# A change to a kernel

A Trainium2 kernel in raw Bass. Each change is traced through the code before it is run; then its result is given, and at the end why.

## The inputs

From the reference program:

~~~python
kernel_name = 'mk_flamingo_gated_d4_seqx_r4_de1ee5'
~~~

The reference program's inputs, by name, type and shape:

~~~text
x: float32 [8, 256, 256]
ctx_1024: float32 [8, 256, 256]
mask_Bx1xSxS2_ik1: int32 [8, 1, 256, 256]
g_xattn: float32 [4]
g_ffn: float32 [4]
L0_ffn_routing_token: float32 [256]
L0_ffn_light_gamma: float32 [256]
L0_ffn_light_w1: float32 [256, 128]
L0_ffn_light_b1: float32 [128]
L0_ffn_light_w2: float32 [128, 256]
L0_ffn_light_b2: float32 [256]
L0_ffn_heavy_gamma: float32 [256]
L0_ffn_heavy_w1: float32 [256, 1024]
L0_ffn_heavy_b1: float32 [1024]
L0_ffn_heavy_w2: float32 [1024, 256]
L0_ffn_heavy_b2: float32 [256]
L1_xattn_Wq: float32 [256, 256]
L1_xattn_bq: float32 [256]
L1_xattn_Wk: float32 [256, 256]
L1_xattn_bk: float32 [256]
L1_xattn_Wv: float32 [256, 256]
L1_xattn_bv: float32 [256]
L1_xattn_Wo: float32 [256, 256]
L1_xattn_bo: float32 [256]
L1_ffn_Wr: float32 [256, 8]
L1_ffn_W1: float32 [8, 256, 1024]
L1_ffn_b1: float32 [8, 1024]
L1_ffn_W2: float32 [8, 1024, 256]
L1_ffn_b2: float32 [8, 256]
L2_xattn_W_q: float32 [256, 256]
L2_xattn_W_k: float32 [256, 256]
L2_xattn_W_v: float32 [256, 256]
L2_xattn_W_o: float32 [256, 256]
L2_xattn_b_o: float32 [256]
L2_ffn_norm_weight: float32 [256]
L2_ffn_gate_w: float32 [8, 256]
L2_ffn_w1: float32 [8, 512, 256]
L2_ffn_b1: float32 [8, 512]
L2_ffn_w2: float32 [8, 256, 512]
L2_ffn_b2: float32 [8, 256]
L3_xattn_Wq: float32 [256, 256]
L3_xattn_bq: float32 [256]
L3_xattn_Wkv: float32 [256, 512]
L3_xattn_bkv: float32 [512]
L3_xattn_Wo: float32 [256, 256]
L3_xattn_bo: float32 [256]
L3_ffn_w1: float32 [1024, 256]
L3_ffn_conv_w: float32 [1024, 1, 3]
L3_ffn_conv_b: float32 [1024]
L3_ffn_w2: float32 [256, 1024]
~~~

## The kernel

This version passes the check below. Parts that the changes do not touch are left out, as marked.

~~~python
from contextlib import ExitStack
import numpy as np
import concourse.bass as bass
from concourse import mybir
F32 = mybir.dt.float32
F32R = mybir.dt.float32r
BF16 = mybir.dt.bfloat16
I32 = mybir.dt.int32
U32 = mybir.dt.uint32
ALU = mybir.AluOpType
ACT = mybir.ActivationFunctionType
AX = mybir.AxisListType
ds = bass.ds
P = 128
B, S, D = 8, 256, 256
HEADS, DH = 16, 16
T = B * S
TILES = T // P
KC = D // P
GROUPS = T // 512
PAIRS = HEADS // 2
STEPS = B * PAIRS
QUADS = STEPS // 2
LAYERS = 4
EXPERTS = 8
SCALE = 1.0 / DH ** 0.5
LN_EPS = 1e-5
RMS_EPS = 1e-6
STACK = 3 * DH + 1
MAXROW = 3 * DH
SLOTS = 4
KEY, TIMES_V, BACK = 3, 4, 5
PROJ_IN = {1: 32, 2: 64, 3: 96}
MASKED = -2.0 ** 100
MAGIC = 1.5 * 2.0 ** 23
NJ = {0: 9, 1: 8, 2: 4}
NT = 2 * T // P + EXPERTS - 1
RING = 4096
BIAS = D + 8 * P
W0 = KC * 9 * P + 9 * D
FED = {0: T // P, 1: 2 * T // P, 2: 2 * T // P, 3: T // P}
AHEAD = 8
LATE = (AHEAD, T // P + 2, 2 * T // P + 2, NT)
CUTS = 4
SPLITS = 2 * CUTS + EXPERTS - 2
ROUTE = 14
RMS = (1, 5)
BY_GROUP = (0, 4, 6)
RMS_AT = 10
HALVES = (3, 5)
# ... lines 51 to 56 stand in the diff
SILU = (0, 2, 1, "0:2", 3, "2:4", 4, 5, 6, "4:6", 7, "6:8")
COLS = {}
def _columns():
    at = 0
    for name, n in [("gate", 8), ("bq1", 2), ("bk1", 2), ("bq3", 2), ("bk3", 2), ("bv1", 2), ("bv3", 2), ("gamma_l", 2), ("gamma_h", 2),
                    ("b1_0", 9), ("norm_w", 2), ("conv_w", 24), ("conv_b", 8),
                    ("part", 1)]:
        COLS[name] = (at, n)
        at += n
    return at
NCOL = _columns()
def build(nc, io, upto=8):
    ctx = ExitStack()
    with ctx:
        def sb(name, shape, dt=F32, stack=ctx):
            return stack.enter_context(nc.sbuf_tensor(name, shape, dt))
        def sem(name, n=None):
            if n is None:
                return ctx.enter_context(nc.semaphore(name))
            return [ctx.enter_context(nc.semaphore(f"{name}{i}")) for i in range(n)]
        x_res = sb("x_res", [P, TILES, D])
        wide = sb("wide", [P, KC * T])
        xnT = wide[:].rearrange("p (c t) -> p c t", c=KC)
        onat = wide[:].rearrange("p (t d) -> p t d", t=TILES)
        xng = sb("xng", [P, 2, 4, D])
        wproj = sb("wproj", [P, 4, KC, D])
        ident = sb("ident", [P, P])
        bar = sb("bar", [P, P], BF16)
        ones = sb("ones", [P, P])
        nm = sb("nm", [P, 2, P])
        cols = sb("cols", [P, NCOL])
        tg = sb("tg", [P, 8])
        st6 = sb("st6", [P, TILES, 6])
        mv = sb("mv", [P, TILES, 2])
        sml = sb("sml", [P, 12, TILES])
        s1 = sb("s1", [P, TILES])
# ... lines 93 to 101 left out
        tile_e = sb("tile_e", [P, 3, NT])
        table = sb("table", [1, 3, NT], I32)
        upto_e = sb("upto_e", [1, 8], I32)
        gone = sb("gone", [P, 2])
        iotas = sb("iotas", [P, P])
        tri = sb("tri", [P, P])
# ... lines 108 to 112 left out
        wslots = wslot[:].rearrange("p s n -> p (s n)")
# ... lines 114 to 116 left out
        stack = sb("stack", [P, SLOTS, 2, PAIRS, S], F32R, at)
# ... lines 118 to 139 left out
        w0h = sb("w0h", [P, W0], F32R, f0)
        w0l = sb("w0l", [P, W0], F32R, f0)
        x0h = sb("x0h", [P, KC, T], F32R, f0)
        x0l = sb("x0l", [P, KC, T], F32R, f0)
# ... lines 144 to 149 left out
        nT = sb("nT", [P, KC, T], BF16, f3)
# ... lines 151 to 175 left out
        idx = sb("idx", [P, NT], U32, fs)
        late = sb("late", [P, NT - 4 * AHEAD, D], F32, fs)
        fs.close()
        in_row = wide[:, 2048:4096].bitcast(BF16).rearrange("p (j n) -> p j n", n=P)
        def tile_in(i, p):
            if isinstance(i, int) and 2 <= i < AHEAD:
                return wide[:, T - (AHEAD - i) * D:T - (AHEAD - i - 1) * D]
# ... lines 183 to 187 left out
        rest = NT - AHEAD
# ... lines 189 to 202 left out
        yg = wslots.rearrange("p (r d) -> p r d", d=D)
        stage_i = wproj[:].rearrange("p w c n -> p (w c n)").bitcast(I32).rearrange("p (b m n) -> p b m n", b=2, m=2)
        mask_b = wslots[:, 4096:8192].bitcast(BF16).rearrange("p (b m n) -> p b m n", b=B, m=2)
        v_in = wslots[:, 0:4096].rearrange("p (t d) -> p t d", d=D)
# ... lines 207 to 210 left out
        def biases(l, e):
            return bb[:, place(e) * BIAS:place(e) * BIAS + D + NJ[l] * P]
        def ctx_at(g):
            return xnT[:, :, g * 512:(g + 1) * 512]
        xt = nc.dram_tensor("x_tokens", (T, D), F32, kind="Internal").ap()
        ys = nc.dram_tensor("ys_sorted", (NT * P, D), F32, kind="Internal").ap()
        parts = nc.dram_tensor("qk_parts", (2, 2, 2 * DH, PAIRS, T), F32, kind="Internal").ap()
        PS = ctx.enter_context(nc.psum_tensor("PS", [P, 8, 512], F32))
        const_in, later_in = sem("const_in"), sem("later_in")
# ... lines 220 to 229 left out
        qhi_done, qlo_done, v_done = sem("qhi_done"), sem("qlo_done"), sem("v_done")
# ... lines 231 to 235 left out
        sc_mm, exp_done = sem("sc_mm"), sem("exp_done")
# ... lines 237 to 243 left out
        w0_in, w_in, wg_in = sem("w0_in"), sem("w_in", 2), sem("wg_in")
# ... lines 245 to 283 left out
        def fed(l):
            return (yo_done, NT * l) if l in (1, 2) else (y_done[l], FED[l])
# ... lines 286 to 291 left out
        block = ctx.enter_context(nc.Block())
        @block.sync
        def _(sp):
            def load_ctx(g):
                sp.dma_start(ctx_at(g), io["ctxT"][:, g * 512:(g + 1) * 512].rearrange("(c p) t -> p c t", p=P)
                             ).then_inc(ctx_in[g], 16)
            for g in range(GROUPS):
                sp.dma_start(x_res[:, 4 * g:4 * g + 4, :],
                             io["x"][g * 512:(g + 1) * 512, :].rearrange("(t p) d -> p t d", p=P)).then_inc(x_in[g], 16)
                if g == 0:
                    sp.dma_start(ident[:], io["ident"]).then_inc(const_in, 16)
                    sp.dma_start(cols[:], io["cols"]).then_inc(const_in, 16)
                load_ctx(g)
            def store_k(l, g):
                sp.wait_ge(khi_done, GROUPS * l + g + 1)
                sp.wait_ge(klo_done, GROUPS * l + g + 1)
                for r, part in enumerate((k_hi(g), k_lo(g))):
                    sp.dma_start(rows_of(1, r, g), part.bitcast(F32)).then_inc(k_out[g % 2], 16)
            def store_q(l, g):
                sp.wait_ge(qhi_done, GROUPS * l + g + 1)
                sp.wait_ge(qlo_done, GROUPS * l + g + 1)
                for r, part in enumerate((q_hi(g), q_lo(g))):
                    sp.dma_start(rows_of(0, r, g), part.bitcast(F32)).then_inc(q_out[g % 2], 16)
            def load_ternary():
                sp.wait_ge(y_done[2], 24)
                sp.dma_start(wslot[:, 0, 0:2048].rearrange("p (c h) -> p c h", c=KC),
                             io["W1_3"].rearrange("(c p) h -> p c h", p=P)).then_inc(w0_in, 16)
                sp.dma_start(wslot[:, 1, 0:2048].rearrange("p (j d) -> p j d", d=D),
                             io["W2_3"].rearrange("(j p) d -> p j d", p=P)).then_inc(w0_in, 16)
            def load_proj(l):
                sp.wait_ge(xo_done[l - 1], B)
                sp.dma_start(wproj[:], io[f"wproj_{l}"].rearrange("w (c p) n -> p w c n", p=P)
                             ).then_inc(wproj_in, 16)
                sp.dma_start(bob[:], io[f"bo_{l}"]).then_inc(wproj_in, 16)
            for l in lo_l:
                if l in (1, 2):
                    if l == 2:
                        sp.wait_ge(lg_mm, GROUPS)
                    sp.dma_start(wg[:], io[f"wg_{l}"].rearrange("(c p) e -> p c e", p=P)).then_inc(wg_in, 16)
                if l == 0:
                    def load_mask(b):
                        for m, name in enumerate(("mask", "maskT")):
                            sp.dma_start(stage_i[:, b % 2, m].rearrange("p (a n) -> p a n", a=2),
                                         io[name][b * S:(b + 1) * S, :].rearrange("(a p) n -> p a n", p=P)
                                         ).then_inc(mask_in[b % 2], 16)
                    for b in range(2):
                        load_mask(b)
                if l == 0:
                    def load_v(g):
                        sp.dma_start(v_in[:, 4 * g:4 * g + 4, :],
                                     io["ctx"][g * 512:(g + 1) * 512, :].rearrange("(t p) d -> p t d", p=P)).then_inc(x_in[g], 16)
                    for g in range(GROUPS):
                        if g == 2:
                            load_v(0)
                            sp.wait_ge(mask_done, 1)
                            load_mask(2)
                        store_k(0, g)
                        store_q(0, g)
                    sp.wait_ge(mask_done, 2)
                    load_mask(3)
                    for g in range(1, GROUPS):
                        load_v(g)
                elif l == 1:
                    for g in range(GROUPS):
                        store_k(l, g)
                    for g in range(GROUPS):
                        store_q(l, g)
                else:
                    for g in range(GROUPS):
                        store_k(l, g)
                    if l == 3:
                        load_ternary()
                    for g in range(GROUPS):
                        store_q(l, g)
                if l == 0:
                    for b in range(4, B):
# ... lines 368 to 382 stand in the diff
                    sp.wait_ge(xo_done[0], B)
                    sp.dma_start(b2b[:], io["b2_0"]).then_inc(later_in, 16)
# ... lines 385 to 390 stand in the diff
                        sp.wait_ge(xn_ready, GROUPS * (2 * l + 1) + g + 1)
                        sp.dma_start(xt[g * 512:(g + 1) * 512, :].rearrange("(t p) d -> p t d", p=P), xn_slot(2 * l + 1, g)
                                     ).then_inc(xt_out, 16)
                    n0 = NT * (l - 1)
                    def load_tile(i, p):
                        sp.wait_ge(xg_mm, n0 + i - AHEAD + 1 if i < AHEAD + 2 else n0 + i - 1)
                        sp.dma_start(xg[:, p], home(i)).then_inc(xg_in[p], 16)
                    def store_tile(i, p):
                        sp.wait_ge(yo_done, n0 + i + 1)
                        sp.dma_start(ys[P * i:P * (i + 1), :], yo[:, p]).then_inc(ys_out[p], 16)
                    for i in range(AHEAD - 3):
                        store_tile(i, i % 2)
                    for i in range(AHEAD, NT):
                        if i in LATE:
                            n = LATE.index(i)
                            sp.wait_ge(late_in[n], 16 * (LATE[n + 1] - i) * l)
                        load_tile(i, i % 2)
                        if 0 <= i - 2 * AHEAD - 2 < GROUPS:
                            load_ctx(i - 2 * AHEAD - 2)
                        store_tile(i - 3, (i - 3) % 2)
                    load_proj(l + 1)
                    for i in range(NT - 3, NT):
                        store_tile(i, i % 2)
            if upto == 8:
                for g in range(GROUPS):
                    sp.wait_ge(y_done[3], 4 * (g + 1))
                    sp.dma_start(io["out"].rearrange("(t p) d -> p t d", p=P)[:, 4 * g:4 * g + 4, :],
                                 x_res[:, 4 * g:4 * g + 4, :]).then_inc(out_done, 16)
                sp.wait_ge(out_done, 16 * GROUPS)
            else:
                if upto % 2:
                    sp.wait_ge(xo_done[upto // 2], OUT[upto // 2])
                else:
                    sp.wait_ge(*ln_ready(upto // 2, upto))
                sp.dma_start(io["out"].rearrange("(t p) d -> p t d", p=P), x_res[:]).then_inc(out_done, 16)
                sp.wait_ge(out_done, 16)
        @block.gpsimd
        def _(pool):
# ... lines 429 to 433 left out
            def load_expert(l, e):
                slot, h = e % 2, NJ[l] * P
                nc.gpsimd.dma_start(w_raw(e)[:, 0:KC * h].rearrange("p (c h) -> p c h", c=KC),
                                    io[f"W1_{l}"][e * D:(e + 1) * D, :].rearrange("(c p) h -> p c h", p=P)
                                    ).then_inc(w_in[slot], 16)
                nc.gpsimd.dma_start(w_raw(e)[:, KC * h:2 * KC * h].rearrange("p (j d) -> p j d", d=D),
                                    io[f"W2_{l}"][e * h:(e + 1) * h, :].rearrange("(j p) d -> p j d", p=P)
                                    ).then_inc(w_in[slot], 16)
            def load_stack(l, b, at):
                of, h = (1, 0)[at // 2], at % 2
                if at == 0 and b >= SLOTS:
                    pool.wait_ge(sc_mm, 2 * STEPS * l + 2 * PAIRS * (b - SLOTS + 1))
# ... lines 446 to 448 left out
                if at == 0 and b < SLOTS:
                    nc.gpsimd.dma_start(stack[MAXROW:MAXROW + 65:64, b % SLOTS, 1].rearrange("p c n -> p (c n)"),
                                        io["ones_rows"]).then_inc(stack_in[b % SLOTS], 16)
# ... lines 452 to 466 left out
                nc.gpsimd.tensor_tensor(x, x, bob[:].unsqueeze(1).broadcast_to([P, 2, D]), ALU.add).then_inc(bias_added, 1)
            def put_rows(l, n):
                j, c, b = QUADS * l + n, 2 * n % PAIRS, 2 * n // PAIRS
                pool.wait_ge(mt_done, j + 1)
                nc.gpsimd.dma_start(stack[MAXROW:MAXROW + 65:64, b % SLOTS, 0, c:c + 2, :].rearrange("p c n -> p (c n)"),
                                    mt[:, j % 4, :]).then_inc(row_in[j % 4], 16)
            for l in lo_l:
                if l:
                    pool.wait_ge(*fed(l - 1))
                    pad_v()
                if l in (1, 2) and ffn(l):
                    if l == 1:
                        pool.wait_ge(y_mm[0], GROUPS * NJ[0])
                        pool.wait_ge(sc_mm, 2 * STEPS)
                    else:
                        pool.wait_ge(y_done[1], FED[1])
                    for e in range(2):
                        load_expert(l, e)
                if l == 0:
                    def make_mask(b):
                        pool.wait_ge(mask_in[b % 2], 32 * (b // 2 + 1))
                        nc.gpsimd.tensor_scalar(mask_b[:, b], stage_i[:, b % 2], 0.0, MASKED, ALU.is_equal, ALU.mult
                                                ).then_inc(mask_done, 1)
                    def take_v(g):
                        pool.wait_ge(x_in[g], 32)
                        nc.gpsimd.tensor_copy(v_heads(4 * g, 4)[:, :, :, 0:DH],
                                              v_in[:, 4 * g:4 * g + 4, :].rearrange("p t (h d) -> p t h d", d=DH)
                                              ).then_inc(v_done, 1)
                    make_mask(0)
                    for at in range(4):
                        load_stack(0, 0, at)
                    make_mask(1)
                else:
                    for at in range(4):
                        load_stack(l, 0, at)
                for at in range(3):
# ... lines 503 to 518 stand in the diff
                        for tap in range(3):
# ... lines 520 to 526 stand in the diff
                                                ).then_inc(w0_scaled, 1)
                        nc.gpsimd.tensor_scalar(w1[:, c, P:], w1[:, c, P:], col("gamma_h", c), None, ALU.mult
                                                ).then_inc(w0_scaled, 1)
                    for w in range(2):
                        pool.wait_ge(w0h_done, w + 1)
# ... lines 532 to 538 stand in the diff
                    pool.wait_ge(bias_scaled, 2)
                    pool.wait_ge(xn_ready, 2 * GROUPS)
                    for g in range(GROUPS):
                        x = x_res[:, 4 * g:4 * g + 4, :]
                        nc.gpsimd.tensor_tensor(x, x, b2b[:, 0, :].unsqueeze(1).broadcast_to([P, 4, D]), ALU.add
                                                ).then_inc(bias_added, 1)
                if l in (1, 2) and ffn(l):
                    n = 2 * KC * NJ[l] * P
                    def load_biases(e):
                        nc.gpsimd.dma_start(biases(l, e), io[f"b_{l}"][e * P:(e + 1) * P, :]).then_inc(bias_in, 16)
                    def split(e):
                        slot = e % 2
                        w, wh, wl = w_raw(e)[:, 0:n], w_hi(e)[:, 0:n], w_lo(e)[:, 0:n]
                        pool.wait_ge(w_in[slot], 32 * (EXPERTS // 2 * (l - 1) + e // 2 + 1))
                        nc.gpsimd.tensor_tensor(wh, w, zero[:].broadcast_to([P, n]), ALU.add).then_inc(split_hi, 1)
                        pool.wait_ge(split_hi, SPLITS * (l - 1) + 2 * CUTS + e - 1)
                        pool.wait_ge(bias_in, 16 * (EXPERTS * (l - 1) + e + 1))
                        nc.gpsimd.tensor_tensor(wl, w, wh.bitcast(F32), ALU.subtract).then_inc(split_done, 1)
                    def fetch(e):
                        if e == 2:
                            pool.wait_ge(split_done, EXPERTS * (l - 1) + 2)
                        else:
                            pool.wait_ge(tiles_done, pool.value_load(upto_e[0:1, e - 3:e - 2], min_val=1, max_val=2 * NT + 2))
                            nc.gpsimd.tensor_tensor(gone[:, 0:1], zero[:], zero[:], ALU.add)
                        load_expert(l, e)
                        if e > 2:
                            load_biases(e)
                    def gather(i, into):
                        return nc.gpsimd.indirect_dma_start(into, None, xt, bass.IndirectOffsetOnAxis(idx[:, i:i + 1], 0))
                    def gather_late(n):
                        for i in range(LATE[n], LATE[n + 1]):
                            gather(i, home(i)).then_inc(late_in[n], 16)
                    pool.wait_ge(xo_done[l], B)
                    for e in range(2):
                        load_biases(e)
                    pool.wait_ge(xt_out, 16 * GROUPS * l)
# ... lines 575 to 593 left out
                    for p in range(2):
                        pool.wait_ge(ys_out[p], 16 * ((NT + 1 - p) // 2) * l)
                    for k in range(FED[l]):
                        if k >= 8:
                            pool.wait_ge(y_done[l], added(k - 8))
                        nc.gpsimd.indirect_dma_start(yg[:, k, :], None, ys,
# ... lines 600 to 602 left out
        def _(pe):
# ... lines 604 to 617 left out
            def keys_values(l, g):
# ... lines 619 to 630 left out
                if g:
                    pe.wait_ge(v_done, GROUPS * l + g)
# ... lines 633 to 638 left out
            def queries(l, g):
# ... lines 640 to 643 left out
                if at == 4:
                    pe.wait_ge(v_done, GROUPS * (l + 1))
# ... lines 646 to 681 left out
            def attend(l):
                for n in range(QUADS + BACK):
                    k = n - KEY
# ... lines 685 to 699 left out
            def scores_nat(l, t):
                s, b, c = STEPS * l + t, t // PAIRS, t % PAIRS
                if t == 0:
                    pe.wait_ge(qlo_done, GROUPS * (l + 1))
                    pe.wait_ge(klo_done, GROUPS * (l + 1))
                    if l:
                        pe.wait_ge(v_done, GROUPS * (l + 1))
                if c == 0:
                    loads = sum(x % SLOTS == b % SLOTS for x in range(B)) * l + b // SLOTS + 1
# ... lines 709 to 712 left out
                for qt in range(2):
                    for h in range(2):
                        rows = slice(64 * h, 64 * h + MAXROW)
# ... lines 716 to 728 left out
            def scores_key(l, t):
                s, b, c = STEPS * l + t, t // PAIRS, t % PAIRS
# ... lines 731 to 735 left out
                for kt in range(2):
                    for h in range(2):
                        rows = slice(64 * h, 64 * h + STACK)
                        mm = pe.matmul(PS[:, 3 + (2 * t + h) % 3, kt * S:(kt + 1) * S], kk[rows, kt * P:(kt + 1) * P],
                                       q[rows], start=(l > 0 or kt == 0), stop=(l > 0), skip_group_check=(l == 0))
                        if l and kt:
                            mm.then_inc(sc_mm, 1)
            def mask_key(t):
                if t % PAIRS == 0:
                    pe.wait_ge(mask_done, t // PAIRS + 1)
                for h in range(2):
                    pe.matmul(PS[:, 3 + (2 * t + h) % 3, :], bar[:], mask_b[:, t // PAIRS, 1], start=False,
                              stop=True, skip_group_check=True).then_inc(sc_mm, 1)
            def times_v(l, n):
                j, b = QUADS * l + n, 2 * n // PAIRS
                pe.wait_ge(exp_done, 4 * j + 4)
                if l == 0 and n % (QUADS // GROUPS) == 0:
                    pe.wait_ge(v_done, n // (QUADS // GROUPS) + 1)
                if n == 0:
                    if l:
                        pe.wait_ge(v_done, GROUPS * (l + 1))
# ... lines 757 to 760 left out
                for kt in range(2):
                    for strip in range(4):
                        t, h = 2 * n + strip // 2, strip % 2
                        head = 2 * (t % PAIRS) + h
# ... lines 765 to 777 left out
            def out_transposes(l, b):
                b0, p = B * (l - 1) + b, b % 2
                pe.wait_ge(o_done, QUADS * l + QUADS // B * (b + 1))
# ... lines 781 to 787 left out
            def out_project(l, b):
                b0, p = B * (l - 1) + b, b % 2
# ... lines 790 to 815 left out
            w0 = lambda w: (w[:, 0:KC * NJ[0] * P].rearrange("p (c h) -> p c h", c=KC),
                            w[:, KC * NJ[0] * P:].rearrange("p (j d) -> p j d", d=D))
            def hidden(n, j):
                q = NJ[0] * n + j
# ... lines 820 to 824 left out
                at, cut = slice(n * 512, (n + 1) * 512), slice(j * P, (j + 1) * P)
# ... lines 826 to 831 left out
            def outputs(n, j):
                nj, p = NJ[0], n % 2
# ... lines 834 to 841 left out
                for t in range(4):
                    o = PS[:, 2 * p + t // 2, (t % 2) * D:(t % 2 + 1) * D]
                    at = slice(t * P, (t + 1) * P)
# ... lines 845 to 849 left out
            def feed():
                todo = [(n, j) for n in range(GROUPS) for j in range(NJ[0])]
# ... lines 852 to 854 left out
                for at, (n, j) in enumerate(todo):
# ... lines 856 to 858 left out
            def sparse(l):
                nj = NJ[l]
                nh = nj // 4
                n0, h0 = NT * (l - 1), NT * (NJ[1] // 4) * (l - 1)
# ... lines 863 to 866 left out
                def a(i, p, turn):
# ... lines 868 to 872 left out
                    else:
                        n = ((NT + 1) // 2 if p == 0 else NT // 2) - AHEAD // 2
# ... lines 875 to 915 left out
                pe.matmul(PS[:, 7, 0:P], tri[:], every, start=True, stop=True).then_inc(pos_mm, 1)
# ... lines 917 to 938 left out
                def turn(i):
                    d(i - 1)
                    if i < NT:
                        offs[i] = ring(i)
                        b(i, i % 4, offs[i])
                    if i + 1 < NT:
                        a(i + 1, (i + 1) % 2, (i + 1) // 2 + 1)
                    e(i - 1, (i - 1) % 4, offs[i - 1])
                for i in range(1, NT + 1):
# ... lines 948 to 952 left out
            def quantised():
# ... lines 954 to 964 left out
                def conv(g, *cs):
                    two = lambda ap: ap.rearrange("p (b t) -> p b t", b=2)
                    for c in cs if g < GROUPS else ():
                        j = CONV_PE.index(c)
# ... lines 969 to 972 left out
                        if m >= 2:
                            last = CONV_PE[(m - 2) % len(CONV_PE)]
                            pe.wait_ge(silu_done, len(SILU) * ((m - 2) // len(CONV_PE)) + SILU.index(last) + 1)
# ... lines 976 to 1013 left out
            for l in lo_l:
# ... lines 1015 to 1017 left out
                if l:
                    out_transposes(l, 0)
                    for b in range(B):
                        if b + 1 < B:
# ... lines 1022 to 1030 left out
                if l in (1, 2):
# ... lines 1032 to 1036 left out
                    pe.wait_ge(xo_done[l], B)
# ... lines 1038 to 1045 left out
                if l:
                    pe.wait_ge(xo_done[l], B)
# ... lines 1048 to 1060 left out
        def _(act):
# ... lines 1062 to 1069 left out
            def half_roots(u, h):
                at, k = slice(8 * h, 8 * h + 8), HALF[u] * h
# ... lines 1072 to 1090 left out
            def values(l, g):
# ... lines 1092 to 1095 left out
                ins.then_inc(v_done, 1)
# ... lines 1097 to 1160 left out
            def exps(l, t):
                s = STEPS * l + t
                j = s // 2
                for h in range(2):
                    act.wait_ge(sc_mm, 2 * s + h + 1)
# ... lines 1166 to 1181 left out
            def attend(l):
                for n in range(QUADS + TIMES_V):
                    k = n - KEY
# ... lines 1185 to 1192 left out
            def take_oT(l, b):
                b0 = B * (l - 1) + b
# ... lines 1195 to 1197 left out
                for kc in range(KC):
                    at = slice(kc * 256, (kc + 1) * 256)
# ... lines 1200 to 1202 left out
            def split_high(l, e, q):
                n, slot = 2 * KC * NJ[l] * P // CUTS, e % 2
                at = slice(q * n, (q + 1) * n)
# ... lines 1206 to 1228 left out
            def feed():
                nj = NJ[0]
# ... lines 1231 to 1240 left out
            def sparse(l):
                nh = NJ[l] // 4
                n0, h0 = NT * (l - 1), NT * (NJ[1] // 4) * (l - 1)
# ... lines 1244 to 1278 left out
                def turn(i):
                    d(i - 1)
                    if i + 1 < NT:
                        pre(i + 1, (i + 1) % 2)
                    if i < NT:
                        b(i, i % 2)
                    if i + 1 < NT:
                        a(i + 1, (i + 1) % 2)
                for i in range(1, NT + 1):
                    turn(i)
            def quantised():
# ... lines 1290 to 1293 left out
                def silu(g, *cs):
                    for c in cs:
                        a = act3[:, g % 2, c, :]
                        if c in CONV_PE:
                            m = len(CONV_PE) * g + CONV_PE.index(c)
                            act.wait_ge(cv_mm, m + 1)
                            nc.scalar.activation(a, PS[:, 6 + m % 2, :], ACT.Silu, bias=col("conv_b", c)).then_inc(silu_done, 1)
                        else:
                            act.wait_ge(cv_done, len(CONV_DVE) * g + CONV_DVE.index(c) + 1)
                            nc.scalar.activation(a, a, ACT.Silu).then_inc(silu_done, 1)
                def sizes(g, c):
                    if c == 0 and g:
                        act.wait_ge(q3_p, Q3P * (g - 1) + 4)
                    act.wait_ge(silu_done, len(SILU) * g + SILU.index(f"{c}:{c + 2}"))
                    nc.scalar.activation(size[:, c:c + 2], act3[:, g % 2, c:c + 2], ACT.Abs).then_inc(silu_done, 1)
                def integers(g):
                    for h in range(2):
                        act.wait_ge(q3_p, Q3P * g + 11 + h)
                        if g:
                            act.wait_ge(y_mm[3], 2 * g - 1 + h)
                        at = slice(h * 256, (h + 1) * 256)
                        nc.scalar.activation(n2[:, :, at], act3[:, g % 2, :, at], ACT.Identity, bias=-MAGIC).then_inc(n2_done, 1)
                for g in range(GROUPS + 1):
                    if g < GROUPS:
                        silu(g, 0)
                        middle(g, 1)
                        silu(g, 2, 1)
                        middle(g, 6)
                        sizes(g, 0)
                        middle(g, 7)
                        silu(g, 3)
                    if g:
                        integers(g - 1)
                    if g < GROUPS:
                        sizes(g, 2)
                        silu(g, 4, 5, 6)
                        sizes(g, 4)
                        silu(g, 7)
                        sizes(g, 6)
            for l in lo_l:
                project(l)
                attend(l)
                if l:
                    for b in range(B):
                        take_oT(l, b)
                        if l in (1, 2) and ffn(l):
                            if b == 6:
                                half_roots(2 * l + 1, 0)
                            split_high(l, b // CUTS, b % CUTS)
                if not ffn(l):
                    continue
# ... lines 1345 to 1351 stand in the diff
                        nc.scalar.activation(w0h[:, at], wslots[:, at], ACT.Identity).then_inc(w0h_done, 1)
                        if w == 0:
                            roots(u)
                elif l == 3:
                    for w, of in enumerate((w1q, w2q)):
                        act.wait_ge(q3_v, 6 + w)
                        nc.scalar.activation(of.rearrange("p c h -> p (c h)"), wslot[:, w, 0:2048], ACT.Identity, bias=-MAGIC
                                             ).then_inc(bc_done, 1)
                    roots(u)
                    act.wait_ge(ln_v[u], 8)
                    for g in range(GROUPS):
                        for t in range(4 * g, 4 * g + 4):
                            ins = nc.scalar.activation(xn_slot(u, g)[:, t % 4, :], x_res[:, t, :], ACT.Identity,
                                                       scale=sml[:, 8, t:t + 1], bias=sml[:, 9, t:t + 1])
                        ins.then_inc(ln_a, 1)
                if l == 3:
                    for g in range(GROUPS):
                        act.wait_ge(row_mm, g + 1)
                        nc.scalar.activation(bcast[:, g, :], PS[:, 4 + g, :], ACT.Identity).then_inc(bc_done, 1)
                if l in (1, 2):
                    norm(l, 0)
                    norm(l, 1)
                    half_roots(u, 1)
                    logits(l, 0)
                    logits(l, 1)
                    norm(l, 2)
                    norm(l, 3)
                    logits(l, 2)
                    logits(l, 3)
                else:
                    for g in range(GROUPS):
                        norm(l, g)
                if l == 0:
                    feed()
                elif l < 3:
                    act.wait_ge(route_v[l], ROUTE)
# ... lines 1388 to 1394 left out
        def _(dve):
# ... lines 1396 to 1425 left out
            def half_variances(u, h):
                at, k = slice(8 * h, 8 * h + 8), HALF[u] * h
# ... lines 1428 to 1589 left out
            def maximum(l, t, h):
# ... lines 1591 to 1596 left out
                if l == 0:
                    b = t // PAIRS
                    if t % PAIRS == 0:
                        dve.wait_ge(mask_done, b + 1)
                    for qt in range(2):
                        row = slice(qt * S, (qt + 1) * S)
# ... lines 1603 to 1615 left out
            def divide(l, n):
                j, b = QUADS * l + n, 2 * n // PAIRS
                dve.wait_ge(rc_done, j + 1)
                at = 64 * (2 * n % PAIRS // 2)
# ... lines 1620 to 1641 left out
            def add_out(l, more):
                for b in range(B):
                    dve.wait_ge(wo_mm, B * (l - 1) + b + 1)
                    dve.wait_ge(bias_added, GROUPS + B * (l - 1) + b + 1)
# ... lines 1646 to 1655 left out
                            half_scales(2 * l + 1, 0)
                        if b < CUTS + 3:
                            layernorm(l, 2 * l + 1, b - CUTS - 1)
                    if b:
                        dve.wait_ge(xo_done[l], b)
                        for t in range(2):
                            stats(2 * l + 1, 2 * b - 2 + t)
                    if halved and b == CUTS:
                        half_variances(2 * l + 1, 0)
                dve.wait_ge(xo_done[l], B)
                for t in range(2):
                    stats(2 * l + 1, 2 * B - 2 + t)
            def split_low(l, e, q):
                n = 2 * KC * NJ[l] * P // CUTS
                at = slice(q * n, (q + 1) * n)
                dve.wait_ge(split_hi, SPLITS * (l - 1) + CUTS * e + q + 1)
                ins = nc.vector.tensor_tensor(w_lo(e)[:, at], w_raw(e)[:, at], w_hi(e)[:, at].bitcast(F32), ALU.subtract)
                if q == CUTS - 1:
                    ins.then_inc(split_done, 1)
            def ternary():
                w1f, w2f = wslot[:, 0, 0:2048], wslot[:, 1, 0:2048]
                ts = nc.vector.tensor_scalar
                steps = [
                    lambda: nc.vector.tensor_scalar(q3[:, 2:4], PS[:, 7, 0:2], 1.0 / (H3 * D), 1e-5, ALU.mult, ALU.max),
                    lambda: nc.vector.reciprocal(q3[:, 4:6], q3[:, 2:4]),
                    lambda: ts(w1f, w1f, q3[:, 4:5], 1.0, ALU.mult, ALU.min),
                    lambda: ts(w2f, w2f, q3[:, 5:6], 1.0, ALU.mult, ALU.min),
                    lambda: ts(w1f, w1f, -1.0, MAGIC, ALU.max, ALU.add),
                    lambda: ts(w2f, w2f, -1.0, MAGIC, ALU.max, ALU.add),
                    lambda: ts(q3[:, 6:7], q3[:, 3:4], tg[:, 7:8], None, ALU.mult),
                ]
                def run(n):
                    if n == 0:
                        dve.wait_ge(q3_mm, 1)
                    else:
                        dve.wait_ge(q3_v, n + 1)
# ... lines 1692 to 1698 stand in the diff
            def add_out0(b):
                dve.wait_ge(o_done, QUADS // B * b + QUADS // B)
                x = x_res[:, ds(2 * b, 2), :].rearrange("p t d -> p (t d)")
                nc.vector.scalar_tensor_tensor(x, wide[:, ds(2 * D * b, 2 * D)], tg[:, 0:1], x, ALU.mult, ALU.add
                                               ).then_inc(xo_done[0], 1)
            def stats_out0(b):
                dve.wait_ge(xo_done[0], b + 1)
                for t in range(2):
                    nc.vector.bn_stats(st6[:, ds(2 * b + t, 1), :].rearrange("p t n -> p (t n)"),
                                       x_res[:, ds(2 * b + t, 1), :].rearrange("p t d -> p (t d)")).then_inc(ln_s, 1)
            def residual_scales():
                gate, n = tg[:, 6:7], 2 * HALF[5]
                nc.vector.tensor_scalar(sml[:, 7, :], sml[:, 8, :], gate, 1.0, ALU.mult, ALU.add).then_inc(ln_v[5], 1)
                nc.vector.tensor_scalar(sml[:, 6, :], sml[:, 8, :], gate, None, ALU.mult).then_inc(ln_v[5], 1)
                dve.wait_ge(ln_v[5], n + 2)
                nc.vector.scalar_tensor_tensor(sml[:, 9, :], mv[:, :, 0], -1.0, sml[:, 6, :], ALU.mult, ALU.mult
                                               ).then_inc(ln_v[5], 1)
            def route(l):
                k = 0
                def then(ins):
                    nonlocal k
                    k = k + 1
                    ins.then_inc(route_v[l], 1)
                    dve.wait_ge(route_v[l], k)
                for g in range(GROUPS):
                    if l == 2 and g == 2:
                        residual_scales()
                    dve.wait_ge(lgn_mm, GROUPS * (l - 1) + g + 1)
                    ts = range(4 * g, 4 * g + 4)
                    then(nc.vector.tensor_copy(lgs[:, 4 * g:4 * g + 4].rearrange("p t e -> p (t e)"), PS[:, 4 + g % 3, 0:32]))
                    for t in ts:
                        ins = nc.vector.max(mx8[:, t, :], lgs[:, t, :])
                    then(ins)
                    for t in ts:
                        ins = nc.vector.max_index(ix8[:, t, :], mx8[:, t, :], lgs[:, t, :])
                    then(ins)
# ... lines 1735 to 1737 left out
            def plan(l):
# ... lines 1739 to 1745 left out
                if l == 1:
                    dve.wait_ge(later_in, 64)
                for m in range(2):
                    nc.vector.tensor_tensor(eq[:, m], iotas[:, 0:8].unsqueeze(1).broadcast_to([P, TILES, 8]),
# ... lines 1750 to 1790 left out
                tt(in_tile, iotas[:, 0:AHEAD].unsqueeze(1).broadcast_to([P, n, AHEAD]),
                   join(tile_of[:]).unsqueeze(2).broadcast_to([P, n, AHEAD]), ALU.is_equal)
                then(tt(in_row[:], iotas[:].unsqueeze(1).broadcast_to([P, n, P]),
                        join(row_of[:]).unsqueeze(2).broadcast_to([P, n, P]), ALU.is_equal))
                ts(ids[:, :, 0:AHEAD], in_tile, col("part"), None, ALU.mult)
                for m in range(2):
                    at = slice(m * TILES, (m + 1) * TILES)
                    ins = tt(ids[:, at, AHEAD:], in_tile[:, at, :], iotas[:, 0:TILES].unsqueeze(2).broadcast_to([P, TILES, AHEAD]),
# ... lines 1799 to 1809 left out
                then(tt(ids_late[:, :, 0:rest], iotas[:, AHEAD:NT].unsqueeze(1).broadcast_to([P, n, rest]),
                        join(tile_of[:]).unsqueeze(2).broadcast_to([P, n, rest]), ALU.is_equal))
                for m in range(2):
                    at = slice(m * TILES, (m + 1) * TILES)
                    ins = tt(ids_late[:, at, rest:], ids_late[:, at, 0:rest],
                             iotas[:, 0:TILES].unsqueeze(2).broadcast_to([P, TILES, rest]), ALU.mult)
                then(ins)
                ts(ids_late[:, :, 0:rest], ids_late[:, :, 0:rest], col("part"), None, ALU.mult).then_inc(hot_done, 1)
                for e in range(8):
                    if e == 0:
                        then(ts(tile_e[:, 0, :], iotas[:, 0:NT], escan[:, es, 0:1], None, ALU.is_ge))
                    else:
                        then(nc.vector.scalar_tensor_tensor(tile_e[:, e % 2, :], iotas[:, 0:NT], escan[:, es, e:e + 1],
# ... lines 1823 to 1831 left out
                ts(upto_e[:], upto[0:1], 1.0 + (NT + 1) * (l - 1), None, ALU.add).then_inc(tables, 1)
# ... lines 1833 to 1836 left out
            def sparse(l):
                nh = NJ[l] // 4
                n0, h0 = NT * (l - 1), NT * (NJ[1] // 4) * (l - 1)
                t0 = (NT + 1) * (l - 1) + 1
# ... lines 1841 to 1854 left out
                def d(i):
                    for h in range(nh):
                        dve.wait_ge(hh_done, h0 + nh * i + h + 1)
                        at = slice(4 * h, 4 * h + 4)
# ... lines 1859 to 1861 left out
                def e(i, p, turn):
                    dve.wait_ge(tiles_done, t0 + i + 1)
                    before = ((NT + 1) // 2 if p == 0 else NT // 2) * (l - 1) + turn - 1
# ... lines 1865 to 1874 left out
                def turn(i):
                    d(i - 1)
                    if i + 1 < NT:
                        a(i + 1, (i + 1) % 2)
                    e(i - 1, (i - 1) % 2, (i - 1) // 2 + 1)
                    if i < NT:
                        pre(i)
                for i in range(1, NT + 1):
# ... lines 1883 to 1912 left out
            def feed():
                for n in range(GROUPS):
                    for j in range(NJ[0]):
                        q = NJ[0] * n + j
# ... lines 1917 to 1930 left out
            def add_feed(n):
                dve.wait_ge(y_mm[0], NJ[0] * (n + 1))
# ... lines 1933 to 1937 left out
            def quantised():
# ... lines 1939 to 1949 left out
                def taps(g, *cs):
# ... lines 1951 to 1953 left out
                    for c in cs:
                        n = len(CONV_DVE) * g + CONV_DVE.index(c)
# ... lines 1956 to 1959 left out
                    for c in cs:
                        n = len(CONV_DVE) * g + CONV_DVE.index(c)
# ... lines 1962 to 1983 left out
                for g in range(GROUPS):
                    q = lambda n: q3g[:, g % 2, n, :]
                    a = act3[:, g % 2]
                    dve.wait_ge(silu_done, len(SILU) * g + SILU.index("2:4") + 1)
                    then(nc.vector.tensor_tensor(size[:, 0:2], size[:, 0:2], size[:, 2:4], ALU.max))
                    dve.wait_ge(silu_done, len(SILU) * g + SILU.index("4:6") + 1)
                    then(nc.vector.tensor_tensor(size[:, 0:2], size[:, 0:2], size[:, 4:6], ALU.max))
                    dve.wait_ge(silu_done, len(SILU) * g + SILU.index("6:8") + 1)
# ... lines 1992 to 2002 left out
                    for h in range(2):
                        at = slice(h * 256, (h + 1) * 256)
                        nc.vector.tensor_tensor(a[:, :, at], a[:, :, at], PS[:, 3, at].unsqueeze(1).broadcast_to([P, NJ3, 256]),
                                                ALU.mult).then_inc(q3_p, 1)
                    for h in range(2):
                        at = slice(h * 256, (h + 1) * 256)
# ... lines 2009 to 2017 left out
            for l in lo_l:
                project(l)
                attend(l)
                if l == 0:
                    add_out0(B - 1)
                    stats_out0(B - 1)
# ... lines 2024 to 2037 left out
                elif l == 0:
                    layernorm(l, u, 0)
                    for g in range(GROUPS):
# ... lines 2041 to 2043 left out
                        at = slice(g * 512, (g + 1) * 512)
# ... lines 2045 to 2055 left out
def constants():
    return {"ones_rows": np.ones((2, PAIRS * S), np.float32), "ident": np.eye(P, dtype=np.float32),
            "tri": np.triu(np.ones((P, P), np.float32), 1),
            "iotas": np.ascontiguousarray(np.broadcast_to(np.arange(P, dtype=np.float32), (P, P)))}
def layout(a):
    c = np.ascontiguousarray
    columns = lambda v: v.reshape(-1, P).T
# ... lines 2063 to 2065 left out
    by_row = np.arange(D).reshape(PAIRS, 2, DH).transpose(1, 2, 0).ravel()
# ... lines 2067 to 2075 left out
        np.arange(P, dtype=np.float32).reshape(P, 1),
    ]
    ctx = a["ctx_1024"].reshape(T, D)
    mask = a["mask_Bx1xSxS2_ik1"].reshape(B, S, S)
    out = constants()
    out.update({
        "x": c(a["x"].reshape(T, D)), "ctx": c(ctx), "ctxT": c(ctx.T[by_row]),
        "mask": c(mask.reshape(T, S)), "maskT": c(mask.transpose(0, 2, 1).reshape(T, S)),
        "cols": c(np.concatenate(table, axis=1)),
        "wproj_1": proj(*(a[f"L1_xattn_W{n}"].T for n in "qkvo")),
# ... lines 2086 to 2089 left out
        "W1_0": c(np.concatenate([a["L0_ffn_light_w1"], a["L0_ffn_heavy_w1"]], axis=1)),
        "W2_0": c(np.concatenate([a["L0_ffn_light_w2"], a["L0_ffn_heavy_w2"]], axis=0)),
# ... lines 2092 to 2097 left out
        "wg_2": c(a["L2_ffn_gate_w"].T),
        "W1_3": c(a["L3_ffn_w1"].T), "W2_3": c(a["L3_ffn_w2"].T),
    })
    return out
def kernel(**inputs):
# ... lines 2103 to 2106 left out
    io = {name: nc.dram_tensor(name + "_dram", a.shape, mybir.dt.from_np(a.dtype), kind="ExternalInput").ap()
          for name, a in arrays.items()}
    io["out"] = nc.dram_tensor("out_dram", (T, D), F32, kind="ExternalOutput").ap()
    build(nc, io)
    got = run_bass_kernel_spmd(nc, [{name + "_dram": a for name, a in arrays.items()}], core_ids=[0])
    return got.results[0]["out_dram"].reshape(B, S, D)
~~~

## The check

Each version is built for the chip and then run in the instruction-level simulator with its race detector on. The run must end, and the outputs must be finite and agree with the reference within bounds. A version can fail by a data race, a semaphore race, a deadlock, NaN or inf, wrong values, a read of memory that it has not written, or a refusal by the build. The simulator fills memory that was never written with NaN and refuses most reads of bytes that still belong to an earlier tile. The race detector takes semaphore waits and drains, with what follows from them, as order. Queue order serves between TensorE's matmuls and transposes, except in the row-tile case below; on another engine it does not order a compute instruction's write after an earlier compute instruction's read, whatever the distance. It also counts as data races, when nothing orders them, two engines on one PSUM bank and 32-partition quadrant, reads included; two matmuls from different row tiles of one tiling mode into one bank and quadrant; and two Pool instructions in which different Q7 cores both read or both write the same 16 partitions, the cores being counted from each operand's start partition. A wait on an engine's compute instruction covers its earlier compute instructions. Most reads of SBUF or PSUM bytes last written under another tensor's name are refused, padding included.

## Change 1, to the kernel above

~~~diff
--- before.py
+++ after.py
@@ -51,6 +51,9 @@
 HALF = {3: 7, 5: 16}
 OUT = {0: B, 1: B, 2: B, 3: B}
 Q3P = 12
+V_STEPS = (0, 6, 13, 20)
+MASK_STEPS = (2, 4, 8, 11, 15, 18)
+W0_STEPS = (17, 18, 19, 20, 22, 23, 24)
 H3 = 1024
 NJ3 = H3 // P
 CONV_PE, CONV_DVE = (0, 2, 3, 4, 5), (1, 6, 7)
@@ -368,15 +371,21 @@
                         sp.wait_ge(mask_done, b - 1)
                         load_mask(b)
                 if l == 0:
-                    sp.wait_ge(v_done, GROUPS)
-                    sp.dma_start(wslots[:, 0:KC * NJ[0] * P].rearrange("p (c h) -> p c h", c=KC),
-                                 io["W1_0"].rearrange("(c p) h -> p c h", p=P)).then_inc(w0_in, 16)
-                    sp.wait_ge(sc_mm, 2 * PAIRS)
-                    sp.dma_start(wslots[:, KC * NJ[0] * P:W0].rearrange("p (j d) -> p j d", d=D),
-                                 io["W2_0"].rearrange("(j p) d -> p j d", p=P)).then_inc(w0_in, 16)
-                    sp.dma_start(ys[2 * T:], io["ctx"][0:NT * P - 2 * T, :]).then_inc(later_in, 16)
-                    sp.dma_start(tri[:], io["tri"]).then_inc(later_in, 16)
-                    sp.dma_start(iotas[:], io["iotas"]).then_inc(later_in, 16)
+                    w1 = wslots[:, 0:KC * NJ[0] * P].rearrange("p (c h) -> p c h", c=KC)
+                    w2 = wslots[:, KC * NJ[0] * P:W0].rearrange("p (j d) -> p j d", d=D)
+                    for k, n in enumerate(W0_STEPS):
+                        if k == 0:
+                            sp.wait_ge(v_done, GROUPS - 1)
+                        if k == 4:
+                            sp.wait_ge(v_done, GROUPS)
+                        sp.wait_ge(sc_mm, 4 * (n - KEY))
+                        if k < 4:
+                            h = slice(k % 2 * W0 // 8, (k % 2 + 1) * W0 // 8)
+                            sp.dma_start(w1[:, k // 2, h], io["W1_0"][k // 2 * P:(k // 2 + 1) * P, h]).then_inc(w0_in, 16)
+                        else:
+                            j = 3 * (k - 4)
+                            sp.dma_start(w2[:, j:j + 3, :],
+                                         io["W2_0"][j * P:(j + 3) * P, :].rearrange("(j p) d -> p j d", p=P)).then_inc(w0_in, 16)
                 if not ffn(l):
                     continue
                 if l == 0:
@@ -385,6 +394,9 @@
                     for g in range(GROUPS):
                         load_ctx(g)
                     load_proj(1)
+                    sp.dma_start(ys[2 * T:], io["ctx"][0:NT * P - 2 * T, :]).then_inc(later_in, 16)
+                    sp.dma_start(tri[:], io["tri"]).then_inc(later_in, 16)
+                    sp.dma_start(iotas[:], io["iotas"]).then_inc(later_in, 16)
                 if l in (1, 2):
                     sp.wait_ge(xo_done[l], B)
                     for g in range(GROUPS):
@@ -503,16 +515,16 @@
                     load_stack(l, 1, at)
                 for n in range(QUADS):
                     put_rows(l, n)
-                    if l == 0 and n % 5 == 0 and n // 5 < GROUPS:
-                        take_v(n // 5)
-                    if l == 0 and n % 3 == 1 and n // 3 + 2 < B:
-                        make_mask(n // 3 + 2)
                     if l and n == 3:
                         scale_bo(l)
                     if l and 4 <= n < 4 + B:
                         add_bo(l, n - 4)
                     if (n + 7) // 4 < B:
                         load_stack(l, (n + 7) // 4, (n + 3) % 4)
+                    if l == 0 and n in V_STEPS:
+                        take_v(V_STEPS.index(n))
+                    if l == 0 and n in MASK_STEPS:
+                        make_mask(2 + MASK_STEPS.index(n))
                 if l == 3 and ffn(3):
                     pool.wait_ge(o_done, QUADS * 4)
                     for j, c in enumerate(CONV_PE):
@@ -520,7 +532,7 @@
                             nc.gpsimd.tensor_scalar(diag(j, tap), ident[:], col("conv_w", tap * NJ3 + c), None, ALU.mult
                                                     ).then_inc(diag_done, 1)
                 if l == 0 and ffn(0):
-                    pool.wait_ge(w0_in, 32)
+                    pool.wait_ge(w0_in, 16 * len(W0_STEPS))
                     w1 = wslots[:, 0:KC * NJ[0] * P].rearrange("p (c h) -> p c h", c=KC)
                     for c in range(KC):
                         nc.gpsimd.tensor_scalar(w1[:, c, 0:P], w1[:, c, 0:P], col("gamma_l", c), None, ALU.mult
@@ -532,7 +544,7 @@
                         at = slice(w * W0 // 2, (w + 1) * W0 // 2)
                         nc.gpsimd.tensor_tensor(w0l[:, at], wslots[:, at], w0h[:, at].bitcast(F32), ALU.subtract
                                                 ).then_inc(w0l_done, 1)
-                    pool.wait_ge(later_in, 64)
+                    pool.wait_ge(later_in, 16)
                     nc.gpsimd.tensor_tensor(b2b[:, 0, :], b2b[:, 0, :], b2b[:, 1, :], ALU.add).then_inc(bias_scaled, 1)
                     pool.wait_ge(bias_scaled, 1)
                     nc.gpsimd.tensor_scalar(b2b[:, 0, :], b2b[:, 0, :], tg[:, 4:5], None, ALU.mult).then_inc(bias_scaled, 1)
@@ -1345,7 +1357,7 @@
                 u = 2 * l + 1
                 if l == 0:
                     act.wait_ge(w0_scaled, 4)
-                    act.wait_ge(w0_in, 32)
+                    act.wait_ge(w0_in, 16 * len(W0_STEPS))
                     act.wait_ge(o_done, QUADS)
                     for w in range(2):
                         at = slice(w * W0 // 2, (w + 1) * W0 // 2)
@@ -1692,7 +1704,7 @@
                     steps[n]().then_inc(q3_v, 1)
                 return [lambda n=n: run(n) for n in range(len(steps))]
             def ternary_sums():
-                dve.wait_ge(w0_in, 64)
+                dve.wait_ge(w0_in, 16 * (len(W0_STEPS) + 2))
                 nc.vector.tensor_reduce(q3[:, 0:1], wslot[:, 0, 0:2048], AX.X, ALU.add, apply_absolute_value=True)
                 nc.vector.tensor_reduce(q3[:, 1:2], wslot[:, 1, 0:2048], AX.X, ALU.add, apply_absolute_value=True
                                         ).then_inc(q3_v, 1)
~~~

### Trace

1. The diff in order:
- Constants: `V_STEPS`, `MASK_STEPS`, `W0_STEPS` (7 entries).
- SP, layer 0: two W0 loads become seven into `wslots`, with waits on `v_done` and `sc_mm` and increments of `w0_in`. The `ys`, `tri` and `iotas` loads on `later_in` leave this place.
- SP after `load_proj(1)`: those three loads reappear.
- Pool loop: `take_v` and `make_mask` get other steps and follow `load_stack`.
- Pool: `w0_in` wait 32 becomes 112. Pool: `later_in` wait 64 becomes 16.
- ACT: `w0_in` 32 becomes 112. DVE: `w0_in` 64 becomes 144.

2. Shapes of the seven loads. `W0 = 2*9*128 + 9*256 = 4608`. `w1` is `wslots[:, 0:2304]`, viewed as 2 x 1152; `w2` is `wslots[:, 2304:4608]`, viewed as 9 x 256. `W0 // 8` is 576. So k=0 writes columns 0:576, k=1 576:1152, k=2 1152:1728, k=3 1728:2304. The source rows are 0:128 for k=0,1 and 128:256 for k=2,3. For k=4,5,6, j is 0,3,6 and the columns are 2304:3072, 3072:3840, 3840:4608. Every column is written once and both sides have equal shapes. Closed.

3. Is old data overwritten while still read? `v_in` is `wslots[:, 0:4096]`, with group g at 1024g. `w1` touches groups 0, 1 and 2, and `sp.wait_ge(v_done, GROUPS - 1)` asks for 3, meaning the first three `take_v` calls. The loads of `w2` touch groups 2 and 3, and k=4 waits for 4. In layer 0 `take_v` runs in order on Pool, and a wait on such a compute instruction covers that engine's earlier compute instructions. `take_v` itself waits on `x_in[g]` at 32, the total of the two loads into that group, so the old DMA write is ordered too. Closed.

4. What of the masks? `mask_b` batch b sits at 4096+512b. Only k=6 reaches it, in 4096:4608, which is batch 0. Its wait is `sc_mm >= 4*(24-3) = 84`, while batch 0's `mask_key` calls end at 16. DVE's use of mask 0 in `maximum` leads to the rows that `put_rows` writes and the key scores take up, though that chain is partly in omitted lines. The removed wait asked for 16, and 84 is stronger. PE delivers `2*STEPS = 128` in layer 0, so every asked value (56 up to 84) exists. Closed as far as printed.

5. Can the new Pool timing deadlock? Quad n belongs to batch n//4, and `put_rows(0, n)` waits for `mt_done`. Masks 2 to 7 are made at n=2,4,8,11,15,18 and are first needed for quads 8,12,16,20,24,28. Each is earlier than its need. On the load side, `load_mask(7)` waits for `mask_done` 6, met at n=11, ahead of `make_mask(7)` at 18. SP reaches the W0 waits only after that load, and those waits block no mask.

6. The values: `take_v` falls at n=0,6,13,20. `times_v(0, n)` waits at n=0,8,16,24 for `v_done` 1,2,3,4. Each take comes at a Pool step below the quad that needs it.
The `load_stack` now ahead of it waits, at n=9, 13, 17 and 21, for `sc_mm` 16, 32, 48 and 64. These mean key quads up to 3, 7, 11 and 15. With `times_v` trailing by about one quad, they need at most values for quads below 15, so `v_done` 2, which is met at n=6. No cycle shows.

7. `w0_in`: seven loads give 112. Both layer-0 waits ask for the full 112, so no subset can meet them. `load_ternary` first waits for `y_done[2]` at 24, well after layer 0, then adds two loads, giving 144, and DVE asks `16 * (7 + 2) = 144`. Closed.

8. `later_in`: does 16 still mean that `b2b` has landed? The printed SP order is `sp.wait_ge(xo_done[0], B)`, then `sp.dma_start(b2b[:], io["b2_0"]).then_inc(later_in, 16)`, four `load_ctx`, `load_proj(1)`, then `ys`, `tri` and `iotas`, each `.then_inc(later_in, 16)`.
`load_ctx` contains no wait. `load_proj(1)` has only `sp.wait_ge(xo_done[0], B)`, which SP has already passed. So SP never waits for the `b2b` load to finish before issuing the other three.

9. Four DMAs, 64 units in all, are then in flight on one semaphore, and Pool does `pool.wait_ge(later_in, 16)`. The units may be, for instance, 15 from `b2b` and one from `ys`, or all 16 from `tri`. The Trainium skill's DMA page states that two DMAs in flight sharing a semaphore can pass a wait before the earlier has landed, and that completion is not FIFO per issuing engine. Issue order therefore does not save the wait. The old 64 was the full total and admitted no such mix.

10. Could Pool's wait be ordered before the later three increments? SP issues them without any wait on Pool after `xo_done[0]`. `bias_scaled` and `bias_added`, which follow the wait, gate nothing on SP before `tri` and `iotas`. Could the wait instead come after `b2b` by another path? Pool's preceding waits, such as `w0h_done`, come from ACT and Pool work on `wslots`, none of which depends on `b2b`. The suspicion stands: different increments can meet the wait. The following Pool `tensor_tensor` on `b2b[:, 0, :]` and `b2b[:, 1, :]` then lacks a proven order after its load as well.

11. Remaining readers of the moved loads: in layer 1 `plan` does `dve.wait_ge(later_in, 64)`, still the total, so `iotas` is covered there. The `tri` matmul's own waits are partly omitted, but it consumes plan data made after that wait. `ys[2*T:]` ends at `NT*P = 4992` rows and takes 896 rows from `ctx`; it is in bounds.

12. Weighing: the buffer overlaps and the loop schedule close, and the full-count waits on `w0_in` close. The `later_in` wait at 16 against four unordered increments exists on every schedule, whatever the timing. The unordered `b2b` read is a consequence of that same wait. The forecast is a semaphore race at Pool's `later_in` wait.

Verdict before the run: it fails with a semaphore race (chance of passing: 6 in 100).

### Result

The version failed with a semaphore race.

~~~text
SemaphoreRace: Pool (I-788) waits for semaphore $101 later_in >= 16, which can be met by SP (I-137) (incremented it to 16) and also by SP (I-147) (incremented it to 64): on hardware the wait may pass after either.
~~~

## Trying a fix

Steps 8 to 10 found this: I-137 fits the `b2b` load and I-147 the `iotas` load, which ends the total of 64. Pool's `later_in >= 16` needs the other three increments ordered after those of `b2b`; a wait on SP supplies that and keeps the early release.

~~~diff
--- before.py
+++ after.py
@@ -395,4 +395,5 @@
                         load_ctx(g)
                     load_proj(1)
+                    sp.wait_ge(later_in, 16)
                     sp.dma_start(ys[2 * T:], io["ctx"][0:NT * P - 2 * T, :]).then_inc(later_in, 16)
                     sp.dma_start(tri[:], io["tri"]).then_inc(later_in, 16)
~~~

Before SP's new wait only the `b2b` load feeds `later_in`, so 16 has one source, and the `ys`, `tri` and `iotas` increments follow it. Pool's 16 then covers `b2b`; the wait for 64 in `plan` still counts all four. SP waits on its own issued load, so no cycle arises. What remains is that an omitted reader of `iotas`, or the new buffer schedule of `wslots`, hides a second fault. Chance of passing: 88 in 100.

The patched version passed the check.

The run confirms that with the added wait, and Pool's wait left at 16, the check passes; it did not run on a chip. The patch cures the fault: the `ys`, `tri` and `iotas` loads start only once `b2b` has landed, so their increments come after those that Pool counts. It gives up their overlap with the `b2b` load. The word "needs" in the try is too strict: the three increments could also have been ordered after Pool's wait. `plan` still waits for the total of 64, and no other printed place needs mending.

## Why change 1 failed

For DMA loads that share a semaphore, a wait for a count is safe from a later increment only if that increment is ordered after the wait or after the increments that the wait counted. The Trainium skill's DMA page gives the reason: loads in flight on one semaphore can fill a count together. Before the change Pool asked for the full total, which no subset meets. A run on a chip could give wrong values: Pool's add may read `b2b` before it has fully landed; no such run is shown.

The trace in hindsight. The forecast before the first run was right, and steps 8 to 10 decided it. One sentence of step 6 is false for the first take: `take_v(0)` runs at n=0, the same number as the quad that needs it, not below it; this is harmless, since nothing Pool waits for at n=0 needs those values. In step 3 the 32 on `x_in[g]` counts one load into `x_res` and one into `v_in`, and is the full total. Step 9's mixes, such as 15 units plus one, are examples and were not run. Steps 4, 5 and 6 leaned in part on omitted lines (the chain through `mt_done`, the waits inside `load_stack`); the patched version, which keeps those schedules, passed, which settles them for the simulator. It also keeps the 112 and 144 on `w0_in`, as step 7 closed.

To carry over. When DMA loads sharing a semaphore are reordered and a wait's count is lowered, check whether the later loads are held back until after that wait or until the counted loads have landed; if neither, then of that semaphore's counts only the full total proves that the first load has landed.
